# A change to a kernel

A Trainium2 kernel in raw Bass for eight cores. Each change is traced through the code before it is run; then its result is given, and at the end why.

## The inputs

From the reference program:

~~~python
kernel_name = 'mk_seq_postln_d2_jaxref_r8_5086c0'
~~~

The reference program's inputs, by name, type and shape, before any split over the cores:

~~~text
L0_attn_x: float32 [16, 256, 128]
L0_attn_log_A: float32 [128, 32]
L0_attn_B_w: float32 [32, 128]
L0_attn_B_b: float32 [32]
L0_attn_C_w: float32 [32, 128]
L0_attn_C_b: float32 [32]
L0_attn_D_skip: float32 [128]
L0_attn_dt_w: float32 [128, 128]
L0_attn_dt_b: float32 [128]
L0_ffn_w_freq_real: float32 [128, 128]
L0_ffn_w_freq_imag: float32 [128, 128]
L0_ffn_bias: float32 [128]
L1_attn_xk: float32 [4, 128, 128]
L1_attn_xv: float32 [4, 128, 128]
L1_attn_time_decay: float32 [128, 1]
L1_attn_time_first: float32 [128, 1]
L1_attn_time_mix_k: float32 [1, 1, 128]
L1_attn_time_mix_v: float32 [1, 1, 128]
L1_attn_time_mix_r: float32 [1, 1, 128]
L1_attn_Wk: float32 [128, 128]
L1_attn_Wv: float32 [128, 128]
L1_attn_Wr: float32 [128, 128]
L1_attn_Wo: float32 [128, 128]
L1_ffn_w_gate: float32 [352, 128]
L1_ffn_w_up: float32 [352, 128]
L1_ffn_w_down: float32 [128, 352]
~~~

## The kernel

This version passes the check below. Parts that the changes do not touch are left out, as marked.

~~~python
from contextlib import ExitStack
import numpy as np
import concourse.bass as bass
from concourse import mybir
F32 = mybir.dt.float32
BF16 = mybir.dt.bfloat16
I32 = mybir.dt.int32
ALU = mybir.AluOpType
ACT = mybir.ActivationFunctionType
AX = mybir.AxisListType
CORES = 8
P = 128
BATCH, SEQ = 16, 256
NSEQ = BATCH // CORES
T = NSEQ * SEQ
NT = T // P
TPS = SEQ // P
NST = 32
DL = P // NST
NG = P // DL
QD = P // 32
# ... lines 22 to 24 left out
QB = 16
WGU = 2 * NFT * P
WQN = WGU + FF
# ... lines 28 to 30 left out
X_STEPS = 9
LEAD = 3
HALF_DOWN = 1.0 - 2.0 ** -24
# ... lines 34 to 61 stand in the diff
TILES_TO = [s * TPS + t0 + n for s, t0, n in UNITS]
UNIT_OF = [u for u, (_, _, n) in enumerate(UNITS) for _ in range(n)]
# ... lines 64 to 70 stand in the diff
        def sem(name):
# ... lines 72 to 94 stand in the diff
        mfftC = sb("mfftC", [P, P])
        cb_rep = sb("cb_rep", [P, P])
        woc = sb("woc", [P, P])
# ... lines 98 to 103 left out
        wam = sb("wam", [P, WQN // QB])
        wsc = sb("wsc", [P, WQN // QB])
        wri = sb("wri", [P, WQN // QB])
        neg = sb("neg", [P, T])
# ... lines 108 to 116 stand in the diff
        hh = [sb(f"hh{i}", [P, T]) for i in range(NH)]
        pp = [sb(f"pp{i}", [P, T]) for i in range(NH)]
        def both(name, shape, dt=F32):
            return [sb(f"{name}{s}", shape, dt) for s in range(NSEQ)]
        yT = both("yT", [P, SEQ])
        squared = sb("squared", [P, 4, NSEQ, TPS, P])
# ... lines 123 to 157 left out
        hqT = tiles("hqT", [P, len(FCH) * P])
        ss4 = tiles("ss4", [P, 1])
        ve4 = tiles("ve4", [P, 1])
# ... lines 161 to 178 stand in the diff
        y_sb = sem("y_out"); l1_mm = sem("centred_product")
        sq1 = sem("norm1_squares"); rs1 = sem("norm1_rstd"); zc_ok = sem("fourier_rows")
        sq2 = sem("norm2_squares"); rs2 = sem("norm2_rstd"); x2_ok = sem("x2_rows")
        x2_tr = sem("x2_transposed"); x2T_ok = sem("x2_transposed_out")
        k_mm = sem("key_product"); v_mm = sem("value_product"); r_mm = sem("gate_product")
        k_min = sem("key_clamped"); kc_ok = sem("key_exp"); kce_ok = sem("key_first")
        kv_ok = sem("key_value"); kve_ok = sem("key_value_first"); sk_ok = sem("key_scan")
        skv_ok = sem("key_value_scan"); wk_ok = sem("denominator"); wkv_ok = sem("numerator")
        rec_ok = sem("denominator_inverse"); th_ok = sem("gate_tanh"); o1_ok = sem("gated_numerator")
        oT_ok = sem("time_mix"); z3_mm = sem("time_mix_rows")
        sq3 = sem("norm3_squares"); rs3 = sem("norm3_rstd"); x3_ok = sem("x3_rows")
        xq_v = sems("x_quant_vector"); xq_tr = sem("x_quant_transposed"); xqT_ok = sem("x_quant_out")
# ... lines 191 to 194 left out
        def blocks(a):
            return a.rearrange("p (b e) -> p b e", e=QB)
        def spread(s):
            return s.unsqueeze(2).to_broadcast([P, s.shape[1], QB])
        def seqs(a):
            return a.rearrange("p (s t) -> p s t", s=NSEQ)
        def tile(a, i):
            return a[:, i * P:(i + 1) * P]
        def cols(u):
            _, t0, n = UNITS[u]
            return slice(t0 * P, (t0 + n) * P)
# ... lines 206 to 231 stand in the diff
            sp.wait_ge(s_out, 16 * NT)
        @block.gpsimd
        def _(pool):
            nc.gpsimd.memset(nhalf[:, :], -0.5).then_inc(g_prep, 1)
            nc.gpsimd.memset(zeros[:, :], 0.0).then_inc(g_prep, 1)
            for s in range(NSEQ):
                nc.gpsimd.memset(x2T[s][:, 0:1], 0.0).then_inc(g_prep, 1)
                nc.gpsimd.memset(sk[s][:, 0:1], 0.0).then_inc(g_prep, 1)
# ... lines 240 to 257 stand in the diff
                nc.gpsimd.tensor_tensor(seqs(pp[i % NH][:, :]), seqs(hh[i % NH][:, :]), slots(crep, i),
                                        ALU.mult).then_inc(read_g, 1)
            def rsqrt(i, u, squares, done):
                s, t0, n = UNITS[u]
                w = slice(t0, t0 + n)
                pool.wait_ge(squares, TILES_TO[u])
                nc.gpsimd.tensor_scalar(ve[s][:, i, w], ss[s][:, i, w], 1.0 / P, LN_EPS, ALU.mult, ALU.add).then_inc(done, 1)
                pool.wait_ge(done, 2 * u + 1)
                nc.gpsimd.tensor_tensor(rstd[s][:, i, w], ve[s][:, i, w], nhalf[:, w], ALU.pow).then_inc(done, 1)
            def numerator(u):
# ... lines 268 to 270 left out
                nc.gpsimd.tensor_tensor(wkv[s][:, c], kve[s][:, c], skv[s][:, c], ALU.add).then_inc(wkv_ok, 1)
# ... lines 272 to 280 left out
            def requantise_h(t):
# ... lines 282 to 284 left out
                nc.gpsimd.tensor_tensor(blocks(hv[t][:, :]), blocks(hn[t][:, :]), spread(hsc[t][:, :]),
                                        ALU.mult).then_inc(h_g[t], 1)
            def back_on_scales(begin, end):
                c, b = slice(begin, end), slice(begin // QB, end // QB)
                pool.wait_ge(w_steps, 6)
                nc.gpsimd.tensor_tensor(wn[:, c], wn[:, c], wp[:, c], ALU.subtract).then_inc(w_pool, 1)
                pool.wait_ge(w_pool, 4 if begin else 2)
                nc.gpsimd.tensor_tensor(blocks(wq[:, c]), blocks(wn[:, c]), spread(wsc[:, b]), ALU.mult).then_inc(w_pool, 1)
            def rsqrt4(t):
                pool.wait_ge(sq4[t], 1)
                nc.gpsimd.tensor_scalar(ve4[t][:, :], ss4[t][:, :], 1.0 / P, LN_EPS, ALU.mult, ALU.add).then_inc(rs4_ok[t], 1)
                pool.wait_ge(rs4_ok[t], 1)
                nc.gpsimd.tensor_tensor(rs4[t][:, :], ve4[t][:, :], nhalf[:, 0:1], ALU.pow).then_inc(rs4_ok[t], 1)
            for i in range(NI):
# ... lines 299 to 304 stand in the diff
                    rsqrt(0, 0, sq1, rs1)
                if i == N0 + 6:
# ... lines 307 to 332 left out
        def _(act):
            def step(ins, name):
                prepared[name] = len(prepared) + 1
# ... lines 336 to 405 stand in the diff
                    step(nc.scalar.activation(woc[:, :], bank[PREP_BANK][:, 2 * P:3 * P], ACT.Copy, scale=0.5), 'woc')
                if 9 <= g < 12:
                    i = g - 9
                    step(nc.scalar.activation(wmix[:, 2 * i, :], mat[:, W_K + i, :], ACT.Copy,
                                              scale=vec[:, V_MK + i:V_MK + i + 1]), f'mix {2 * i}')
                    step(nc.scalar.activation(wmix[:, 2 * i + 1, :], mat[:, W_K + i, :], ACT.Copy,
                                              scale=cst[:, C_1MK + i:C_1MK + i + 1]), f'mix {2 * i + 1}')
            def gate_up_weights():
                for o, b, name, n in ((wgT, UP_BANK[0], 'wgT', 5), (wuT, G_BANK[0], 'wuT', 6)):
                    act.wait_ge(p_prep, n)
                    step(nc.scalar.activation(o[:, :], bank[b][:, 0:FF], ACT.Copy), name)
# ... lines 417 to 420 left out
            def y_out(u):
                s, c = UNITS[u][0], cols(u)
                act.wait_ge(red_ok, (B0, len(BATCHES))[s])
                nc.scalar.activation(yT[s][:, c], bank[Y_BANK[s]][:, c], ACT.Copy).then_inc(y_sb, 1)
# ... lines 425 to 445 left out
            def key(u):
# ... lines 447 to 450 left out
                nc.scalar.activation(kce[s][:, c], kc[s][:, c], ACT.Identity, bias=cst[:, C_EPS:C_EPS + 1],
                                     scale=cst[:, C_FIRST:C_FIRST + 1]).then_inc(kce_ok, 1)
# ... lines 453 to 465 left out
            def x3_rows(u):
                s = UNITS[u][0]
                act.wait_ge(rs3, 2 * u + 2)
                for k, t in enumerate(tiles_of(u)):
                    nc.scalar.activation(tile(x3[s][:, :], t), tile(bank[A_BANK[u]][:, :], k), ACT.Copy,
                                         scale=rstd[s][:, 2, t:t + 1]).then_inc(x3_ok, 1)
# ... lines 472 to 478 left out
            def h_out(t):
                act.wait_ge(h_tr[t], 1)
                nc.scalar.activation(hqT[t][:, 0:2 * P], bank[UP_BANK[t]][:, 0:2 * P], ACT.Copy).then_inc(hqT_ok[t], 1)
                nc.scalar.activation(hqT[t][0:96, 2 * P:3 * P], bank[UP_BANK[t]][0:96, 2 * P:3 * P], ACT.Copy).then_inc(hqT_ok[t], 1)
            def squares4(t):
                s, i = divmod(t, TPS)
# ... lines 485 to 487 left out
            def out_rows(t):
                act.wait_ge(rs4_ok[t], 2)
# ... lines 490 to 507 stand in the diff
                if i == N0 + 10:
                    x2_rows(0)
# ... lines 510 to 555 left out
            out_rows(2)
            out_rows(3)
# ... lines 558 to 588 stand in the diff
            def scan(i):
                dve.wait_ge(drive_ok, i + 1)
                dve.wait_ge(decay_ok, i + 1)
                if i >= NH:
                    dve.wait_ge(read_g, READ_COUNT[i - NH])
                nc.vector.tensor_tensor_scan(hh[i % NH][:, :], av[i % NB][:, :], bank[U_BANK[i % NU_BANK]][:, :], 0.0,
# ... lines 595 to 601 stand in the diff
                                        ALU.mult).then_inc(read_v, 1)
            def rounded_weights(step):
                if step == 0:
                    dve.wait_ge(w_pool, 1)
                    nc.vector.tensor_single_scalar(wp[:, :].bitcast(I32), wn[:, :].bitcast(I32), EXP_MASK,
                                                   ALU.bitwise_and).then_inc(w_steps, 1)
                if step == 1:
                    dve.wait_ge(w_steps, 4)
                    nc.vector.tensor_scalar(wp[:, :], wp[:, :], 1.0, MAGIC, ALU.max, ALU.mult).then_inc(w_steps, 1)
                if step == 2:
                    dve.wait_ge(w_steps, 5)
                    nc.vector.scalar_tensor_tensor(wn[:, :], wn[:, :], HALF_DOWN, wp[:, :], ALU.mult,
                                                   ALU.add).then_inc(w_steps, 1)
# ... lines 615 to 659 left out
            def quantise_x(u, begin, end):
                s, c = UNITS[u][0], cols(u)
                b = slice(c.start // QB, c.stop // QB)
                for step in range(begin, end):
# ... lines 664 to 667 left out
                    if step == 0:
                        ins = nc.vector.tensor_reduce(xam[s][:, b], blocks(x3[s][:, c]), AX.X, ALU.max,
                                                      apply_absolute_value=True)
# ... lines 671 to 688 left out
            def hidden(t, begin, end):
                for step in range(begin, end):
# ... lines 691 to 695 left out
                    if step == 1:
                        ins = nc.vector.tensor_reduce(ham[t][:, :], blocks(hv[t][:, :]), AX.X, ALU.max,
                                                      apply_absolute_value=True)
# ... lines 699 to 716 left out
            def regrid_h(t):
                dve.wait_ge(h_v[t], 7)
                nc.vector.tensor_tensor(hn[t][:, :], hn[t][:, :], hp[t][:, :], ALU.subtract).then_inc(h_g[t], 1)
            def rescale_h(t):
# ... lines 721 to 727 stand in the diff
            drive(1)
            for i in range(1, NI):
                if i + 1 < NI:
                    drive(i + 1)
# ... lines 732 to 737 stand in the diff
                        read(i)
                if i == N0 + 6:
# ... lines 740 to 786 left out
        def _(pe):
            def mm(o, lhsT, rhs, start=True, stop=True, **kw):
# ... lines 789 to 883 stand in the diff
                    mm(o[:, 2 * P:3 * P], mat[:, W_O, :], mat[:, W_CEN, :]).then_inc(p_prep, 1)
            def gate_up_transposes():
                pe.wait_ge(w_pool, 3)
                pe.wait_ge(x3_ok, TILES_TO[0])
                weights(bank[UP_BANK[0]], [(f, P, wq[0:n, j * P:(j + 1) * P], n) for j, (f, n) in enumerate(FCH)])
                weights(bank[G_BANK[0]], [(f, P, wq[0:n, (NFT + j) * P:(NFT + j + 1) * P], n) for j, (f, n) in enumerate(FCH)])
            def down_transposes():
                pe.wait_ge(w_pool, 5)
# ... lines 892 to 909 left out
            def product(i, o, u, done):
                s, c = UNITS[u][0], cols(u)
                mm(o, wmix[:, 2 * i, :], x2T[s][:, c.start + 1:c.stop + 1], True, False)
                mm(o, wmix[:, 2 * i + 1, :], x2T[s][:, c], False, True).then_inc(done, 1)
# ... lines 914 to 921 left out
            def gate_product(u):
                c = cols(u)
# ... lines 924 to 930 stand in the diff
                for k, t in enumerate(tiles_of(u)):
                    o = tile(bank[A_BANK[u]][:, :], k)
                    mm(o, x2T[s][:, 1 + t * P:1 + (t + 1) * P], mat[:, W_CEN, :], True, False)
# ... lines 934 to 943 left out
            def gate_up(t):
# ... lines 945 to 948 left out
                mm(bank[UP_BANK[t]][:, 0:FF], tile(xqT[s][:, :], i), wuT[:, :]).then_inc(gu_mm[t], 1)
# ... lines 950 to 954 left out
            def down(t):
# ... lines 956 to 958 left out
                mm(o, ident, tile(x3[s][:, :], i), True, False)
                pe.wait_ge(hqT_ok[t], 2)
                for j, (f, n) in enumerate(FCH):
# ... lines 962 to 984 stand in the diff
            keep_warm(4, Y_BANK[1])
            time_mix_rows(0)
            keep_warm(5, Y_BANK[1])
            x2_transpose(1)
            keep_warm(1, Y_BANK[1])
# ... lines 990 to 1022 left out
def constants():
    i = np.arange(P)
    ang = 2.0 * np.pi * ((i[:, None] * i[None, :]) % P) / P
    cos, sin = np.cos(ang), np.sin(ang)
    centre = np.eye(P) - 1.0 / P
# ... lines 1028 to 1038 stand in the diff
    log_a = a("L0_attn_log_A").reshape(QD, NG // QD, DL, NST).transpose(2, 3, 1, 0).reshape(P, NG)
    vecs = np.concatenate([col("L0_attn_dt_b"), rep("L0_attn_B_b"), rep("L0_attn_C_b"), col("L0_attn_D_skip"),
                           col("L1_attn_time_decay"), col("L1_attn_time_first"), col("L1_attn_time_mix_k"),
                           col("L1_attn_time_mix_v"), col("L1_attn_time_mix_r"), col("L0_ffn_bias"), log_a], axis=1)
    slots = {W_ID: ident, W_B: np.tile(a("L0_attn_B_w").T, (1, DL)),
             W_C: np.tile(a("L0_attn_C_w").T, (1, DL)), W_CEN: centre,
             W_FR: a("L0_ffn_w_freq_real"), W_FI: a("L0_ffn_w_freq_imag"), W_COS: cos, W_SIN: sin, W_NSIN: nsin,
             W_K: a("L1_attn_Wk").T, W_V: a("L1_attn_Wv").T, W_R: a("L1_attn_Wr").T, W_O: a("L1_attn_Wo")}
    mats = np.stack([slots[i] for i in range(NW)], axis=1)
    wq = np.zeros((P, WQN), np.float32)
    for i, n in enumerate(("L1_ffn_w_gate", "L1_ffn_w_up")):
# ... lines 1050 to 1068 stand in the diff
~~~

## The check

Each version is built for the chip and then run in the instruction-level simulator with its race detector on. The run must end, and the outputs must be finite and agree with the reference within bounds. A version can fail by a data race, a semaphore race, a deadlock, NaN or inf, wrong values, a read of memory that it has not written, or a refusal by the build. The simulator fills memory that was never written with NaN and refuses most reads of bytes that still belong to an earlier tile. The race detector takes semaphore waits and drains, with what follows from them, as order. Queue order serves between TensorE's matmuls and transposes, except in the row-tile case below; on another engine it does not order a compute instruction's write after an earlier compute instruction's read, whatever the distance. It also counts as data races, when nothing orders them, two engines on one PSUM bank and 32-partition quadrant, reads included; two matmuls from different row tiles of one tiling mode into one bank and quadrant; and two Pool instructions in which different Q7 cores both read or both write the same 16 partitions, the cores being counted from each operand's start partition. A wait on an engine's compute instruction covers its earlier compute instructions. Most reads of SBUF or PSUM bytes last written under another tensor's name are refused, padding included.

## Change 1, to the kernel above

~~~diff
--- before.py
+++ after.py
@@ -34,28 +34,27 @@
 MAGIC = 1.5 * 2.0 ** 22
 (V_DTB, V_BB, V_CB, V_D, V_DECAY, V_FIRST, V_MK, V_MV, V_MR, V_BIAS, V_LOGA) = range(11)
 NV = V_LOGA + NG
+F_DT, F_ID4 = NV, NV + P
+F_X = F_ID4 + 32
 (W_B, W_C, W_ID, W_FR, W_FI, W_COS, W_SIN, W_NSIN, W_K, W_V, W_R, W_O, W_CEN, W_G) = range(14)
 NW = W_CEN + 1
 (C_LAM0, C_FIRST, C_LAM, C_EPS, C_D1, C_1MK, C_1MV, C_1MR) = range(8)
-NF = 4
-NM = 8
+NGL = NG // QD
 NB, NH = 4, 8
-WHOLE = 8
-ITEMS = [[(g, 0), (g, 1)] for g in range(WHOLE)]
-ITEMS += [[(g, s), (g + 1, s)] for s in range(NSEQ) for g in range(WHOLE, NG, 2)]
+ITEMS = [(gl, q, s) for s in range(NSEQ) for gl in range(0, NGL, 2) for q in range(QD)]
 NI = len(ITEMS)
-N0 = NI - (NG - WHOLE) // 2
-BATCHES = [list(range(i, i + 4)) for i in range(0, WHOLE, 4)] + [[i, i + 1] for i in range(WHOLE, NI, 2)]
+N0 = NI // NSEQ
+BATCHES = [list(range(i, i + QD)) for i in range(0, NI, QD)]
 BATCH_OF = [b for b, items in enumerate(BATCHES) for _ in items]
 B0 = BATCH_OF[N0 - 1] + 1
 RED_LAG = 5
-VEC_READS = (3, 5, 7, 24, NI - 1)
+VEC_READS = (NI - 1,)
 READ_COUNT = [sum(j not in VEC_READS for j in range(i + 1)) for i in range(NI)]
 READ_COUNT_V = [sum(j in VEC_READS for j in range(i + 1)) for i in range(NI)]
 DT_BANK, U_BANK = (0, 1), (2, 3, 4)
 Y_BANK = (5, 6)
 NU_BANK = len(U_BANK)
-BC_BANK = (4, 7)
+Z_BANK, B_BC, C_BC = 1, 7, 4
 PREP_BANK = 7
 UNITS = [(0, 0, TPS)] + [(1, t, 1) for t in range(TPS)]
 NU = len(UNITS)
@@ -64,7 +63,7 @@
 A_BANK, B_BANK = (7, 0, 2), (4, 1, 3)
 V_BANK, V_COL = (Y_BANK[0], A_BANK[1], A_BANK[2]), (0, SEQ, SEQ)
 G_BANK, UP_BANK = (7, 4, 0, 2), (5, 6, 1, 3)
-def build(nc, first_in, mats, wq_in, pick_in, out):
+def build(nc, first_in, mats, wq_in, red_in, out):
     with ExitStack() as ctx:
         def sb(name, shape, dt=F32):
             return ctx.enter_context(nc.sbuf_tensor(name, shape, dt))
@@ -72,23 +71,20 @@
             return ctx.enter_context(nc.semaphore(name))
         def sems(name, n=NU):
             return [sem(f"{name}{i}") for i in range(n)]
-        first = sb("first", [P, T + NV + P])
-        xt, vec, w_dt = first[:, 0:T], first[:, T:T + NV], first[:, T + NV:]
+        first = sb("first", [P, F_X + T])
+        vec, w_dt, id4, xt = first[:, 0:NV], first[:, F_DT:F_DT + P], first[:, F_ID4:F_X], first[:, F_X:]
         mat = sb("mat", [P, NW + 1, P])
         ident = mat[:, W_ID, :]
         wq = sb("wq", [P, WQN])
-        pick = sb("pick", [P, 92])
-        id3, red = pick[0:96, 0:32], pick[:, 32:92]
-        idle = sb("idle", [P, SEQ], BF16)
+        red = sb("red", [P, 60])
+        idle = sb("idle", [P, T], BF16)
         cst = sb("cst", [P, 8])
         asc = sb("asc", [P, NG])
         zeros = sb("zeros", [P, SEQ])
         lam_row = sb("lam_row", [P, SEQ])
         nhalf = sb("nhalf", [P, TPS])
         diag = sb("diag", [P, P])
-        sel = sb("sel", [96, NG // QD, DL, NST], BF16)
-        selp = sb("selp", [P, (NM - NF) // QD, QD, DL, NST], BF16)
-        sel32 = sb("sel32", [P, NF // QD, QD, DL, NST])
+        sel = sb("sel", [P, NGL, DL, NST])
         biasb = sb("biasb", [P, P])
         pq = sb("pq", [P, 2, P])
         mfftT = sb("mfftT", [P, P])
@@ -108,9 +104,6 @@
         pos = sb("pos", [P, T])
         dtt = sb("dtt", [P, T])
         uu = sb("uu", [P, T])
-        rest = sb("rest", [P, 2, T])
-        part = sb("part", [P, 2, 3, T], BF16)
-        du3 = sb("du3", [96, 2, QD, T], BF16)
         brep = sb("brep", [P, T])
         crep = sb("crep", [P, T])
         av = [sb(f"av{i}", [P, T]) for i in range(NB)]
@@ -161,18 +154,15 @@
         rs4 = tiles("rs4", [P, 1])
         yo = tiles("yo", [P, P])
         bank = [ctx.enter_context(nc.psum_tensor(f"bank{i}", [P, T], F32)) for i in range(8)]
-        s_first = sem("x_vecs_dt_loaded"); s_bc = sem("bc_weights_identity_loaded")
-        s_sel = sem("selectors_loaded"); s_wq = sem("ffn_weights_loaded"); s_late = sem("late_mats_loaded")
+        s_first = sem("x0_vecs_dt_loaded"); s_bc = sem("bc_weights_loaded"); s_x1 = sem("x1_loaded")
+        s_id = sem("identity_loaded"); s_red = sem("reduction_loaded"); s_wq = sem("ffn_weights_loaded"); s_late = sem("late_mats_loaded")
         s_out = sem("out_stored")
         idle_ok = sem("idle_operand"); g_prep = sem("gpsimd_prep"); a_prep = sem("scalar_prep"); v_prep = sem("vector_prep")
         p_prep = sem("tensor_prep")
-        sel_ok = sem("selectors_gpsimd"); w_steps = sem("weight_quant_vector"); w_pool = sem("weight_quant_gpsimd")
-        dt_mm = sem("dt_product"); b_mm = sem("b_product"); c_mm = sem("c_product")
+        sel_v = sem("selectors_vector"); sel_g = sem("selectors_gpsimd"); w_steps = sem("weight_quant_vector"); w_pool = sem("weight_quant_gpsimd")
+        z_mm = sem("dt_product"); b_mm = sem("b_product"); c_mm = sem("c_product")
         sp_abs = sem("softplus_scalar"); sp_pos = sem("softplus_positive"); dt_ok = sem("dt_ready")
         u_ok = sem("u_ready"); b_ok = sem("b_ready"); c_ok = sem("c_ready")
-        hi_dt = sem("dt_parts_scalar"); hi_u = sem("u_parts_scalar")
-        lo_dt = sem("dt_parts_gpsimd"); lo_u = sem("u_parts_gpsimd")
-        moved = sem("parts_moved")
         dt_sp = sem("dt_spread"); u_sp = sem("u_spread"); decay_ok = sem("decay"); drive_ok = sem("drive")
         state_ok = sem("state"); read_g = sem("read_gpsimd"); read_v = sem("read_vector")
         red_ok = sem("batch_reduced")
@@ -206,26 +196,21 @@
         def tiles_of(u):
             _, t0, n = UNITS[u]
             return range(t0, t0 + n)
+        def seq_cols(s):
+            return slice(s * SEQ, (s + 1) * SEQ)
         def slots(a, i):
-            (_, s0), (_, s1) = ITEMS[i]
-            if s0 != s1:
-                return seqs(a[:, :])
-            return a[:, s0 * SEQ:(s0 + 1) * SEQ].unsqueeze(1).to_broadcast([P, 2, SEQ])
+            return a[:, seq_cols(ITEMS[i][2])].unsqueeze(1).to_broadcast([P, 2, SEQ])
         block = ctx.enter_context(nc.Block())
         prepared = {}
         @block.sync
         def _(sp):
-            sp.dma_start(first[:, :], first_in).then_inc(s_first, 16)
-            sp.dma_start(mat[:, W_B:W_ID + 1, :], mats[:, W_B:W_ID + 1, :]).then_inc(s_bc, 16)
+            sp.dma_start(first[:, 0:F_X + SEQ], first_in[:, 0:F_X + SEQ]).then_inc(s_first, 16)
+            sp.dma_start(mat[:, W_B:W_ID, :], mats[:, W_B:W_ID, :]).then_inc(s_bc, 16)
+            sp.dma_start(first[:, F_X + SEQ:], first_in[:, F_X + SEQ:]).then_inc(s_x1, 16)
+            sp.dma_start(ident, mats[:, W_ID, :]).then_inc(s_id, 16)
+            sp.dma_start(red[:, :], red_in).then_inc(s_red, 16)
             sp.dma_start(wq[:, :], wq_in).then_inc(s_wq, 16)
-            sp.dma_start(pick[:, :], pick_in).then_inc(s_sel, 16)
             sp.dma_start(mat[:, W_FR:NW, :], mats[:, W_FR:NW, :]).then_inc(s_late, 16)
-            for j, (done, u_done) in enumerate(((hi_dt, hi_u), (hi_dt, hi_u), (lo_dt, lo_u))):
-                sp.wait_ge(done, min(j + 1, 2))
-                sp.wait_ge(u_done, min(j + 1, 2))
-                for q in range(QD):
-                    sp.dma_start(du3[32 * j:32 * j + 32, :, q, :],
-                                 part[32 * q:32 * q + 32, :, j, :]).then_inc(moved, 16)
             for t in range(NT):
                 sp.wait_ge(yo_ok[t], 1)
                 sp.dma_start(out[t * P:(t + 1) * P, :], yo[t][:, :]).then_inc(s_out, 16)
@@ -240,18 +225,21 @@
                 nc.gpsimd.memset(skv[s][:, 0:1], 0.0).then_inc(g_prep, 1)
             for a in av:
                 nc.gpsimd.memset(seqs(a[:, :])[:, :, 0:1], 0.0).then_inc(g_prep, 1)
-            pool.wait_ge(s_sel, 16)
-            nc.gpsimd.tensor_scalar(sel[:, :, :, :], id3[:, :].rearrange("p (g d) -> p g d", d=DL).unsqueeze(3)
-                                    .to_broadcast([96, NG // QD, DL, NST]), 1.0, None, ALU.mult).then_inc(sel_ok, 1)
-            for k, (whole, hi, lo) in enumerate(((dtt, hi_dt, lo_dt), (uu, hi_u, lo_u))):
-                pool.wait_ge(hi, 1)
-                nc.gpsimd.tensor_tensor(rest[:, k, :], whole[:, :], part[:, k, 0, :], ALU.subtract).then_inc(lo, 1)
-            for k, (hi, lo) in enumerate(((hi_dt, lo_dt), (hi_u, lo_u))):
-                pool.wait_ge(hi, 2)
-                pool.wait_ge(lo, 1)
-                nc.gpsimd.tensor_tensor(part[:, k, 2, :], rest[:, k, :], part[:, k, 1, :], ALU.subtract).then_inc(lo, 1)
+            pool.wait_ge(s_first, 16)
+            nc.gpsimd.tensor_copy(sel[:, 2:, :, :], id4[:, 2 * DL:].rearrange("p (g d) -> p g d", d=DL).unsqueeze(3)
+                                  .to_broadcast([P, NGL - 2, DL, NST])).then_inc(sel_g, 1)
             pool.wait_ge(c_ok, 1)
+            def second_dt_u():
+                c = seq_cols(1)
+                pool.wait_ge(sp_pos, 2)
+                pool.wait_ge(sp_abs, 6)
+                nc.gpsimd.tensor_tensor(dtt[:, c], pos[:, c], neg[:, c], ALU.add).then_inc(dt_ok, 1)
+                pool.wait_ge(dt_ok, 2)
+                pool.wait_ge(s_x1, 16)
+                nc.gpsimd.tensor_tensor(uu[:, c], dtt[:, c], xt[:, c], ALU.mult).then_inc(u_ok, 1)
             def read(i):
+                if i == N0:
+                    pool.wait_ge(c_ok, 2)
                 pool.wait_ge(state_ok, i + 1)
                 if i >= NH:
                     pool.wait_ge(red_ok, BATCH_OF[i - NH] + 1)
@@ -299,6 +287,8 @@
                 if i not in VEC_READS:
                     read(i)
                 if i == 6:
+                    second_dt_u()
+                if i == 8:
                     pool.wait_ge(w_steps, 3)
                     nc.gpsimd.tensor_tensor(blocks(wn[:, :]), blocks(wq[:, :]), spread(wri[:, :]), ALU.mult).then_inc(w_pool, 1)
                 if i == N0 + 4:
@@ -336,70 +326,69 @@
                 ins.then_inc(a_prep, 1)
             nc.scalar.preload_act_table_set("natural_log_exp_and_others")
             act.wait_ge(s_first, 16)
-            step(nc.scalar.activation(cst[:, C_LAM0:C_LAM0 + 1], vec[:, V_DECAY:V_DECAY + 1], ACT.Exp), 'decay')
-            step(nc.scalar.activation(cst[:, C_FIRST:C_FIRST + 1], vec[:, V_FIRST:V_FIRST + 1], ACT.Exp), 'first')
             step(nc.scalar.activation(asc[:, :], vec[:, V_LOGA:V_LOGA + NG], ACT.Exp), 'minus A')
-            step(nc.scalar.activation(cst[:, C_D1:C_D1 + 1], vec[:, V_D:V_D + 1], ACT.Identity, bias=1.0), 'd plus 1')
-            step(nc.scalar.activation(cst[:, C_1MK:C_1MR + 1], vec[:, V_MK:V_MR + 1], ACT.Identity, scale=-1.0, bias=1.0), '1 - mix')
+            def softplus(s):
+                c = seq_cols(s)
+                z = bank[PREP_BANK if s else Z_BANK][:, 0:SEQ]
+                act.wait_ge(z_mm, s + 1)
+                nc.scalar.activation(neg[:, c], z, ACT.Abs, bias=vec[:, V_DTB:V_DTB + 1]).then_inc(sp_abs, 1)
+                act.wait_ge(sp_abs, 3 * s + 1)
+                nc.scalar.activation(neg[:, c], neg[:, c], ACT.Exp, scale=-1.0).then_inc(sp_abs, 1)
+                act.wait_ge(sp_abs, 3 * s + 2)
+                nc.scalar.activation(neg[:, c], neg[:, c], ACT.Ln, bias=1.0).then_inc(sp_abs, 1)
+            softplus(0)
             act.wait_ge(a_prep, prepared['minus A'])
             step(nc.scalar.activation(asc[:, :], asc[:, :], ACT.Copy, scale=-1.0), 'A')
-            act.wait_ge(dt_mm, 1)
-            nc.scalar.activation(neg[:, :], bank[DT_BANK[0]][:, :], ACT.Abs, bias=vec[:, V_DTB:V_DTB + 1]).then_inc(sp_abs, 1)
-            act.wait_ge(sp_abs, 1)
-            nc.scalar.activation(neg[:, :], neg[:, :], ACT.Exp, scale=-1.0).then_inc(sp_abs, 1)
-            act.wait_ge(sp_abs, 2)
-            nc.scalar.activation(neg[:, :], neg[:, :], ACT.Ln, bias=1.0).then_inc(sp_abs, 1)
-            act.wait_ge(b_mm, 1)
-            nc.scalar.activation(brep[:, :], bank[BC_BANK[0]][:, :], ACT.Identity,
-                                 bias=vec[:, V_BB:V_BB + 1]).then_inc(b_ok, 1)
-            act.wait_ge(c_mm, 1)
-            nc.scalar.activation(crep[:, :], bank[BC_BANK[1]][:, :], ACT.Identity,
-                                 bias=vec[:, V_CB:V_CB + 1]).then_inc(c_ok, 1)
-            act.wait_ge(s_bc, 16)
-            act.wait_ge(a_prep, prepared['d plus 1'])
-            step(nc.scalar.activation(diag[:, :], ident, ACT.Copy, scale=cst[:, C_D1:C_D1 + 1]), 'diag')
+            act.wait_ge(a_prep, prepared['A'])
             def decay(i):
                 act.wait_ge(dt_sp, i + 1)
                 if i >= NB:
                     act.wait_ge(state_ok, i - NB + 1)
-                (g0, s0), (g1, s1) = ITEMS[i]
+                gl, q, _ = ITEMS[i]
                 a, dt = seqs(av[i % NB][:, :]), seqs(bank[DT_BANK[i % 2]][:, :])
-                if g0 == g1:
-                    ins = nc.scalar.activation(a[:, :, 1:SEQ], dt[:, :, 1:SEQ], ACT.Exp, scale=asc[:, g0:g0 + 1])
-                else:
-                    nc.scalar.activation(a[:, 0, 1:SEQ], dt[:, 0, 1:SEQ], ACT.Exp, scale=asc[:, g0:g0 + 1])
-                    ins = nc.scalar.activation(a[:, 1, 1:SEQ], dt[:, 1, 1:SEQ], ACT.Exp, scale=asc[:, g1:g1 + 1])
+                for k in range(2):
+                    g = (gl + k) * QD + q
+                    ins = nc.scalar.activation(a[:, k, 1:SEQ], dt[:, k, 1:SEQ], ACT.Exp, scale=asc[:, g:g + 1])
                 ins.then_inc(decay_ok, 1)
-            def split_high():
-                act.wait_ge(dt_ok, 1)
-                nc.scalar.activation(part[:, 0, 0, :], dtt[:, :], ACT.Copy).then_inc(hi_dt, 1)
-                act.wait_ge(u_ok, 1)
-                nc.scalar.activation(part[:, 1, 0, :], uu[:, :], ACT.Copy).then_inc(hi_u, 1)
-            def split_middle_dt():
-                act.wait_ge(lo_dt, 1)
-                nc.scalar.activation(part[:, 0, 1, :], rest[:, 0, :], ACT.Copy).then_inc(hi_dt, 1)
-            def split_middle_u():
-                act.wait_ge(lo_u, 1)
-                nc.scalar.activation(part[:, 1, 1, :], rest[:, 1, :], ACT.Copy).then_inc(hi_u, 1)
+            def second_b_c():
+                c = seq_cols(1)
+                act.wait_ge(c_mm, 2)
+                nc.scalar.activation(brep[:, c], bank[PREP_BANK][:, 0:SEQ], ACT.Identity,
+                                     bias=vec[:, V_BB:V_BB + 1]).then_inc(b_ok, 1)
+                nc.scalar.activation(crep[:, c], bank[PREP_BANK][:, SEQ:T], ACT.Identity,
+                                     bias=vec[:, V_CB:V_CB + 1]).then_inc(c_ok, 1)
             def prep(g):
+                if g == 1:
+                    step(nc.scalar.activation(cst[:, C_D1:C_D1 + 1], vec[:, V_D:V_D + 1], ACT.Identity, bias=1.0), 'd plus 1')
+                    act.wait_ge(s_id, 16)
+                    act.wait_ge(a_prep, prepared['d plus 1'])
+                    step(nc.scalar.activation(diag[:, :], ident, ACT.Copy, scale=cst[:, C_D1:C_D1 + 1]), 'diag')
+                if g == 2:
+                    step(nc.scalar.activation(cst[:, C_LAM0:C_LAM0 + 1], vec[:, V_DECAY:V_DECAY + 1], ACT.Exp), 'decay')
+                    step(nc.scalar.activation(cst[:, C_FIRST:C_FIRST + 1], vec[:, V_FIRST:V_FIRST + 1], ACT.Exp), 'first')
+                    step(nc.scalar.activation(cst[:, C_1MK:C_1MR + 1], vec[:, V_MK:V_MR + 1], ACT.Identity, scale=-1.0, bias=1.0), '1 - mix')
                 if g == 4:
-                    act.wait_ge(a_prep, prepared['A'])
+                    softplus(1)
+                if g == 7:
+                    second_b_c()
+                if g == 8:
+                    act.wait_ge(a_prep, prepared['decay'])
                     step(nc.scalar.activation(cst[:, C_LAM:C_LAM + 1], cst[:, C_LAM0:C_LAM0 + 1], ACT.Exp, scale=-1.0), 'lam')
                     act.wait_ge(a_prep, prepared['lam'])
                     step(nc.scalar.activation(lam_row[:, :], zeros[:, :], ACT.Identity, bias=cst[:, C_LAM:C_LAM + 1]), 'lam row')
                     step(nc.scalar.activation(cst[:, C_EPS:C_EPS + 1], zeros[:, 0:1], ACT.Copy, bias=K_EPS), 'eps')
                     step(nc.scalar.activation(biasb[:, :], zeros[:, 0:P], ACT.Identity, bias=vec[:, V_BIAS:V_BIAS + 1]), 'bias')
-                if g == 9:
+                if g == 11:
                     act.wait_ge(p_prep, 1)
                     step(nc.scalar.activation(pq[:, :, :], bank[PREP_BANK][:, 0:2 * P].rearrange("p (a b) -> p a b", b=P),
                                               ACT.Copy, scale=1.0 / P), 'pq')
-                if g == 11:
+                if g == 13:
                     act.wait_ge(p_prep, 2)
                     step(nc.scalar.activation(mfftT[:, :], bank[PREP_BANK][:, 0:P], ACT.Copy), 'mfftT')
-                if g == 13:
+                if g == 15:
                     act.wait_ge(p_prep, 3)
                     step(nc.scalar.activation(mfftC[:, :], bank[PREP_BANK][:, 0:P], ACT.Copy), 'mfftC')
-                if g == 15:
+                if g == 17:
                     act.wait_ge(p_prep, 4)
                     step(nc.scalar.activation(mat[:, W_G, :], bank[PREP_BANK][:, 0:P], ACT.Copy), 'G')
                     step(nc.scalar.activation(cb_rep[:, :], bank[PREP_BANK][:, P:2 * P], ACT.Copy), 'cb')
@@ -490,18 +479,12 @@
                 nc.scalar.activation(yo[t][:, :], bank[G_BANK[t]][:, 0:P], ACT.Copy, scale=rs4[t][:, :]).then_inc(yo_ok[t], 1)
             for i in range(NI):
                 decay(i)
-                if i == 0:
-                    split_high()
-                if i == 1:
-                    split_middle_dt()
-                if i == 2:
-                    split_middle_u()
                 if i == N0 - 2:
                     nc.scalar.preload_act_table_set("exp_and_others")
                 prep(i)
-                if i == N0 + 4:
+                if i == N0 + 5:
                     y_out(0)
-                if i == N0 + 5:
+                if i == N0 + 6:
                     squares1(0)
                 if i == N0 + 9:
                     squares2(0)
@@ -558,31 +541,45 @@
         @block.vector
         def _(dve):
             nc.vector.memset(idle[:, :], 0.0).then_inc(idle_ok, 1)
-            dve.wait_ge(s_bc, 16)
-            for gl in range(NF // QD):
-                nc.vector.tensor_copy(sel32[:, gl, :, :, :], ident.rearrange("p (q d) -> p q d", q=QD)[:, :, DL * gl:DL * gl + DL]
-                                      .unsqueeze(3).to_broadcast([P, QD, DL, NST])).then_inc(v_prep, 1)
-            dve.wait_ge(s_wq, 16)
-            nc.vector.tensor_reduce(wam[:, :], blocks(wq[:, :]), AX.X, ALU.max,
-                                    apply_absolute_value=True).then_inc(w_steps, 1)
             dve.wait_ge(s_first, 16)
-            dve.wait_ge(sp_abs, 1)
-            nc.vector.tensor_scalar(pos[:, :], bank[DT_BANK[0]][:, :], vec[:, V_DTB:V_DTB + 1], 0.0,
-                                    ALU.add, ALU.max).then_inc(sp_pos, 1)
-            dve.wait_ge(sp_pos, 1)
-            dve.wait_ge(sp_abs, 3)
-            nc.vector.tensor_tensor(dtt[:, :], pos[:, :], neg[:, :], ALU.add).then_inc(dt_ok, 1)
-            dve.wait_ge(dt_ok, 1)
-            nc.vector.tensor_tensor(uu[:, :], dtt[:, :], xt[:, :], ALU.mult).then_inc(u_ok, 1)
-            dve.wait_ge(w_steps, 1)
-            nc.vector.tensor_scalar(wsc[:, :], wam[:, :], 1.0 / 6.0, 1e-12, ALU.mult, ALU.max).then_inc(w_steps, 1)
-            for gl in range((NM - NF) // QD):
-                nc.vector.tensor_copy(selp[:, gl, :, :, :], ident.rearrange("p (q d) -> p q d", q=QD)
-                                      [:, :, NF + DL * gl:NF + DL * gl + DL]
-                                      .unsqueeze(3).to_broadcast([P, QD, DL, NST])).then_inc(v_prep, 1)
-            dve.wait_ge(w_steps, 2)
-            nc.vector.reciprocal(wri[:, :], wsc[:, :]).then_inc(w_steps, 1)
+            nc.vector.tensor_copy(sel[:, 0:2, :, :], id4[:, 0:2 * DL].rearrange("p (g d) -> p g d", d=DL).unsqueeze(3)
+                                  .to_broadcast([P, 2, DL, NST])).then_inc(sel_v, 1)
+            def positive(s):
+                c = seq_cols(s)
+                dve.wait_ge(sp_abs, 3 * s + 1)
+                nc.vector.tensor_scalar(pos[:, c], bank[PREP_BANK if s else Z_BANK][:, 0:SEQ], vec[:, V_DTB:V_DTB + 1], 0.0,
+                                        ALU.add, ALU.max).then_inc(sp_pos, 1)
+            def first_b_c():
+                c = seq_cols(0)
+                dve.wait_ge(b_mm, 1)
+                nc.vector.tensor_scalar(brep[:, c], bank[B_BC][:, 0:SEQ], vec[:, V_BB:V_BB + 1], None,
+                                        ALU.add).then_inc(b_ok, 1)
+                dve.wait_ge(c_mm, 1)
+                nc.vector.tensor_scalar(crep[:, c], bank[C_BC][:, 0:SEQ], vec[:, V_CB:V_CB + 1], None,
+                                        ALU.add).then_inc(c_ok, 1)
+            def first_dt_u():
+                c = seq_cols(0)
+                dve.wait_ge(sp_pos, 1)
+                dve.wait_ge(sp_abs, 3)
+                nc.vector.tensor_tensor(dtt[:, c], pos[:, c], neg[:, c], ALU.add).then_inc(dt_ok, 1)
+                dve.wait_ge(dt_ok, 1)
+                nc.vector.tensor_tensor(uu[:, c], dtt[:, c], xt[:, c], ALU.mult).then_inc(u_ok, 1)
+            def weight_scales():
+                dve.wait_ge(s_wq, 16)
+                nc.vector.tensor_reduce(wam[:, :], blocks(wq[:, :]), AX.X, ALU.max,
+                                        apply_absolute_value=True).then_inc(w_steps, 1)
+                dve.wait_ge(w_steps, 1)
+                nc.vector.tensor_scalar(wsc[:, :], wam[:, :], 1.0 / 6.0, 1e-12, ALU.mult, ALU.max).then_inc(w_steps, 1)
+                dve.wait_ge(w_steps, 2)
+                nc.vector.reciprocal(wri[:, :], wsc[:, :]).then_inc(w_steps, 1)
+            positive(0)
+            first_b_c()
+            first_dt_u()
             def drive(i):
+                if i == 0:
+                    dve.wait_ge(b_ok, 1)
+                if i == N0:
+                    dve.wait_ge(b_ok, 2)
                 dve.wait_ge(u_sp, i + 1)
                 driven = seqs(bank[U_BANK[i % NU_BANK]][:, :])
                 nc.vector.tensor_tensor(driven, driven, slots(brep, i), ALU.mult).then_inc(drive_ok, 1)
@@ -595,7 +592,7 @@
                                              ALU.mult, ALU.add).then_inc(state_ok, 1)
             def read(i):
                 dve.wait_ge(state_ok, i + 1)
-                dve.wait_ge(c_ok, 1)
+                dve.wait_ge(c_ok, 1 if i < N0 else 2)
                 if i >= NH:
                     dve.wait_ge(red_ok, BATCH_OF[i - NH] + 1)
                 nc.vector.tensor_tensor(seqs(pp[i % NH][:, :]), seqs(hh[i % NH][:, :]), slots(crep, i),
@@ -721,7 +718,6 @@
                 dve.wait_ge(h_g[t], 2)
                 nc.vector.tensor_tensor(blocks(hv[t][:, :]), blocks(hn[t][:, :]), spread(hsc[t][:, :]),
                                         ALU.mult).then_inc(h_g[t], 1)
-            dve.wait_ge(b_ok, 1)
             dve.wait_ge(g_prep, 2 + 3 * NSEQ + NB)
             drive(0)
             scan(0)
@@ -732,6 +728,10 @@
                 scan(i)
                 if i - 1 in VEC_READS:
                     read(i - 1)
+                if i == 4:
+                    weight_scales()
+                if i == 5:
+                    positive(1)
                 if i == NI - 1:
                     clamp(0)
                     if i in VEC_READS:
@@ -789,95 +789,102 @@
                 return nc.tensor.matmul(o, lhsT, rhs, start=start, stop=stop, **kw)
             pe.wait_ge(idle_ok, 1)
             for _ in range(11):
-                mm(bank[Y_BANK[0]][:, 0:SEQ], idle[:, 0:P], idle[:, :])
+                mm(bank[Y_BANK[0]][:, 0:SEQ], idle[:, 0:P], idle[:, 0:SEQ])
             pe.wait_ge(s_first, 16)
-            mm(bank[DT_BANK[0]][:, :], w_dt, xt[:, :]).then_inc(dt_mm, 1)
+            mm(bank[Z_BANK][:, 0:SEQ], w_dt, xt[:, seq_cols(0)]).then_inc(z_mm, 1)
             pe.wait_ge(s_bc, 16)
-            mm(bank[BC_BANK[0]][:, :], mat[:, W_B, :], xt[:, :]).then_inc(b_mm, 1)
-            mm(bank[BC_BANK[1]][:, :], mat[:, W_C, :], xt[:, :]).then_inc(c_mm, 1)
-            def spread_to(o, i, src, each, parts):
-                (g0, s0), (g1, s1) = ITEMS[i]
-                if g0 == g1:
-                    gl, q = divmod(g0, QD)
-                    if g0 < NF:
-                        return mm(o[:, :], sel32[32*q:32*q+32, gl, q, :, :].rearrange("p d n -> p (d n)"), src[32*q:32*q+32, :])
-                    if g0 < NM:
-                        for j in range(3):
-                            ins = mm(o[:, :], selp[:, gl - NF // QD, q, :, :].rearrange("p d n -> p (d n)"), each[:, j, :],
-                                     j == 0, j == 2)
-                        return ins
-                    return mm(o[:, :], sel[:, gl, :, :].rearrange("p d n -> p (d n)"), parts[:, q, :])
-                for k, (g, s) in enumerate(ITEMS[i]):
-                    gl, q = divmod(g, QD)
-                    ins = mm(o[:, k * SEQ:(k + 1) * SEQ], sel[:, gl, :, :].rearrange("p d n -> p (d n)"),
-                             parts[:, q, s * SEQ:(s + 1) * SEQ])
-                return ins
+            mm(bank[B_BC][:, 0:SEQ], mat[:, W_B, :], xt[:, seq_cols(0)]).then_inc(b_mm, 1)
+            mm(bank[C_BC][:, 0:SEQ], mat[:, W_C, :], xt[:, seq_cols(0)]).then_inc(c_mm, 1)
+            def spread_to(o, src, i, k):
+                gl, q, s = ITEMS[i]
+                rows = slice(32 * q, 32 * q + 32)
+                return mm(o[:, k * SEQ:(k + 1) * SEQ], sel[rows, gl + k, :, :].rearrange("p d n -> p (d n)"),
+                          src[rows, seq_cols(s)])
+            def spread_dt(i, k):
+                if k == 0:
+                    if i % N0 == 0:
+                        pe.wait_ge(dt_ok, 1 + i // N0)
+                    if i == 1:
+                        pe.wait_ge(sp_pos, 1)
+                    if i == QD:
+                        pe.wait_ge(sel_g, 1)
+                    if i >= 2:
+                        pe.wait_ge(decay_ok, i - 1)
+                ins = spread_to(bank[DT_BANK[i % 2]], dtt, i, k)
+                if k == 1:
+                    ins.then_inc(dt_sp, 1)
+            def spread_u(i, k):
+                if k == 0:
+                    if i % N0 == 0:
+                        pe.wait_ge(u_ok, 1 + i // N0)
+                    if i == U_BANK.index(C_BC):
+                        pe.wait_ge(c_ok, 1)
+                    if i >= NU_BANK:
+                        pe.wait_ge(state_ok, i - NU_BANK + 1)
+                ins = spread_to(bank[U_BANK[i % NU_BANK]], uu, i, k)
+                if k == 1:
+                    ins.then_inc(u_sp, 1)
             def spread_item(i):
-                if i == 0:
-                    pe.wait_ge(dt_ok, 1)
-                    pe.wait_ge(v_prep, NF // QD)
-                if i == 1:
-                    pe.wait_ge(sp_pos, 1)
-                if i == NF:
-                    for done in (hi_dt, hi_u, lo_dt, lo_u):
-                        pe.wait_ge(done, 2)
-                    pe.wait_ge(v_prep, NF // QD + (NM - NF) // QD)
-                if i == NM:
-                    pe.wait_ge(moved, 16 * 3 * QD)
-                    pe.wait_ge(sel_ok, 1)
-                if i >= 2:
-                    pe.wait_ge(decay_ok, i - 1)
-                spread_to(bank[DT_BANK[i % 2]], i, dtt, part[:, 0, :, :], du3[:, 0, :, :]).then_inc(dt_sp, 1)
-                if i == 0:
-                    pe.wait_ge(u_ok, 1)
-                if i == NU_BANK - 1:
-                    pe.wait_ge(b_ok, 1)
-                if i >= NU_BANK:
-                    pe.wait_ge(state_ok, i - NU_BANK + 1)
-                if i >= N0 + 2:
-                    keep_warm(2, U_BANK[i % NU_BANK])
-                spread_to(bank[U_BANK[i % NU_BANK]], i, uu, part[:, 1, :, :], du3[:, 1, :, :]).then_inc(u_sp, 1)
+                for k in range(2):
+                    spread_u(i, k)
+                    if i + 1 < NI:
+                        spread_dt(i + 1, k)
             def skip():
                 pe.wait_ge(a_prep, prepared['diag'])
+                pe.wait_ge(s_x1, 16)
                 for s in range(NSEQ):
                     mm(bank[Y_BANK[s]][:, 0:SEQ], diag[:, :], xt[:, s * SEQ:(s + 1) * SEQ], True, False,
                        skip_group_check=True)
-            def reduce_batch(b):
+            def reduce_batch(b, k):
                 last = BATCHES[b][-1]
-                pe.wait_ge(read_g, READ_COUNT[last])
-                if READ_COUNT_V[last]:
-                    pe.wait_ge(read_v, READ_COUNT_V[last])
-                for s in range(NSEQ):
-                    for i in BATCHES[b]:
-                        for k, (g, si) in enumerate(ITEMS[i]):
-                            if si == s:
-                                gl, q = divmod(g, QD)
-                                ins = mm(bank[Y_BANK[s]][32 * q:32 * q + 32, 0:SEQ], red[:, 28 - 4 * gl:60 - 4 * gl],
-                                         pp[i % NH][:, k * SEQ:(k + 1) * SEQ], False, gl == NG // QD - 1,
-                                         skip_group_check=True)
-                ins.then_inc(red_ok, 1)
+                if b == 0 and k == 0:
+                    pe.wait_ge(s_red, 16)
+                if k == 0:
+                    pe.wait_ge(read_g, READ_COUNT[last])
+                    if READ_COUNT_V[last]:
+                        pe.wait_ge(read_v, READ_COUNT_V[last])
+                for i in BATCHES[b]:
+                    gl, q, s = ITEMS[i]
+                    ins = mm(bank[Y_BANK[s]][32 * q:32 * q + 32, 0:SEQ], red[:, 28 - 4 * (gl + k):60 - 4 * (gl + k)],
+                             pp[i % NH][:, k * SEQ:(k + 1) * SEQ], False, gl + k == NGL - 1, skip_group_check=True)
+                if k == 1:
+                    ins.then_inc(red_ok, 1)
+            def second_dt():
+                pe.wait_ge(s_x1, 16)
+                pe.wait_ge(b_ok, 1)
+                mm(bank[PREP_BANK][:, 0:SEQ], w_dt, xt[:, seq_cols(1)]).then_inc(z_mm, 1)
+            def second_b_c():
+                pe.wait_ge(sp_abs, 4)
+                pe.wait_ge(sp_pos, 2)
+                mm(bank[PREP_BANK][:, 0:SEQ], mat[:, W_B, :], xt[:, seq_cols(1)]).then_inc(b_mm, 1)
+                mm(bank[PREP_BANK][:, SEQ:T], mat[:, W_C, :], xt[:, seq_cols(1)]).then_inc(c_mm, 1)
             def weights(o, parts, by=ident):
                 for at, n, src, m in parts:
                     ins = mm(o[0:n, at:at + m], src, by[0:m, 0:m])
                 ins.then_inc(p_prep, 1)
             def prep(g):
                 o = bank[PREP_BANK]
-                if g == 8:
+                if g == 3:
+                    second_dt()
+                if g == 6:
+                    second_b_c()
+                if g == 10:
                     pe.wait_ge(s_late, 16)
-                    pe.wait_ge(c_ok, 1)
+                    pe.wait_ge(s_id, 16)
+                    pe.wait_ge(c_ok, 2)
                     mm(o[:, 0:P], mat[:, W_FR, :], mat[:, W_COS, :], True, False)
                     mm(o[:, 0:P], mat[:, W_FI, :], mat[:, W_SIN, :], False, True)
                     mm(o[:, P:2 * P], mat[:, W_FI, :], mat[:, W_COS, :], True, False)
                     mm(o[:, P:2 * P], mat[:, W_FR, :], mat[:, W_NSIN, :], False, True).then_inc(p_prep, 1)
-                if g == 10:
+                if g == 12:
                     pe.wait_ge(a_prep, prepared['pq'])
                     mm(o[:, 0:P], mat[:, W_COS, :], pq[:, 0, :], True, False)
                     mm(o[:, 0:P], mat[:, W_NSIN, :], pq[:, 1, :], False, False)
                     mm(o[:, 0:P], ident, ident, False, True).then_inc(p_prep, 1)
-                if g == 12:
+                if g == 14:
                     pe.wait_ge(a_prep, prepared['mfftT'])
                     mm(o[:, 0:P], mfftT[:, :], mat[:, W_CEN, :]).then_inc(p_prep, 1)
-                if g == 14:
+                if g == 16:
                     pe.wait_ge(a_prep, prepared['mfftC'])
                     mm(o[:, 0:P], mat[:, W_CEN, :], mfftC[:, :])
                     mm(o[:, P:2 * P], biasb[:, :], mat[:, W_CEN, :])
@@ -924,7 +931,7 @@
                 product(2, bank[B_BANK[u]][:, 0:c.stop - c.start], u, r_mm)
             def keep_warm(n, b):
                 for _ in range(n):
-                    mm(bank[b][:, :], sel[:, 0, :, :].rearrange("p d n -> p (d n)"), du3[:, 0, 0, :])
+                    mm(bank[b][:, :], idle[:, 0:P], idle[:, :])
             def time_mix_rows(u):
                 s = UNITS[u][0]
                 pe.wait_ge(kv_ok, u + 1)
@@ -962,23 +969,25 @@
                     ins = mm(o, hqT[t][0:n, j * P:(j + 1) * P], wdT[0:n, j, :], False, j == len(FCH) - 1)
                 ins.then_inc(z4_mm[t], 1)
             summed = 0
+            pe.wait_ge(sel_v, 1)
+            for k in range(2):
+                spread_dt(0, k)
             for i in range(NI):
                 spread_item(i)
                 if i == 3:
                     skip()
                 prep(i)
-                if i == N0 + 2:
+                while summed < 2 * len(BATCHES) and BATCHES[summed // 2][-1] + RED_LAG + summed % 2 <= i:
+                    reduce_batch(summed // 2, summed % 2)
+                    summed += 1
+                if i == N0 + 6:
                     pe.wait_ge(a_prep, prepared['woc'])
-                while summed < len(BATCHES) and BATCHES[summed][-1] + RED_LAG <= i:
-                    reduce_batch(summed)
-                    summed += 1
-                if i == N0 + 5:
                     centred(0)
             x2_transpose(0)
             key_product(0)
             value_product(0)
-            for b in range(summed, len(BATCHES)):
-                reduce_batch(b)
+            for b in range(summed, 2 * len(BATCHES)):
+                reduce_batch(b // 2, b % 2)
             gate_product(0)
             centred(1)
             centred(2)
@@ -1028,11 +1037,11 @@
     red = np.zeros((DL, NST, 60), np.float32)
     for dl in range(DL):
         red[dl, :, 28 + dl] = 1.0
-    id3 = np.tile(np.eye(32, dtype=np.float32), (3, 1))
+    id4 = np.tile(np.eye(32, dtype=np.float32), (QD, 1))
     f = lambda a: a.astype(np.float32)
-    return f(np.eye(P)), f(centre), f(cos), f(sin), f(-sin), id3, red.reshape(P, 60)
+    return f(np.eye(P)), f(centre), f(cos), f(sin), f(-sin), id4, red.reshape(P, 60)
 def layout(v):
-    ident, centre, cos, sin, nsin, id3, red = constants()
+    ident, centre, cos, sin, nsin, id4, red = constants()
     a = lambda n: np.asarray(v[n])
     col = lambda n: a(n).reshape(-1, 1)
     rep = lambda n: np.tile(a(n).reshape(-1, 1), (DL, 1))
@@ -1050,19 +1059,17 @@
         for j, (f, m) in enumerate(FCH):
             wq[0:m, (i * NFT + j) * P:(i * NFT + j + 1) * P] = a(n)[f:f + m]
     wq[:, WGU:] = a("L1_ffn_w_down")
-    pick = np.zeros((P, 92), np.float32)
-    pick[0:96, 0:32], pick[:, 32:] = id3, red
-    return {"mats": mats, "wq": wq, "pick": pick}, np.concatenate([vecs, a("L0_attn_dt_w").T], axis=1)
+    return {"mats": mats, "wq": wq, "red": red}, np.concatenate([vecs, a("L0_attn_dt_w").T, id4], axis=1)
 def kernel(**inputs):
     import concourse.bacc as bacc
     from concourse.bass_utils import run_bass_kernel_spmd
     nc = bacc.Bacc("TRN2", target_bir_lowering=False, num_devices=CORES)
     x = np.asarray(inputs["L0_attn_x"]).reshape(CORES, T, P)
     shared, vecs_dt = layout(inputs)
-    maps = [{"in_" + n: np.ascontiguousarray(v) for n, v in dict(shared, first=np.concatenate([x[c].T, vecs_dt], axis=1)).items()}
+    maps = [{"in_" + n: np.ascontiguousarray(v) for n, v in dict(shared, first=np.concatenate([vecs_dt, x[c].T], axis=1)).items()}
             for c in range(CORES)]
     ins = {n: nc.dram_tensor(n, v.shape, mybir.dt.from_np(v.dtype), kind="ExternalInput").ap() for n, v in maps[0].items()}
     out = nc.dram_tensor("out_rows", (T, P), F32, kind="ExternalOutput").ap()
-    build(nc, ins["in_first"], ins["in_mats"], ins["in_wq"], ins["in_pick"], out)
+    build(nc, ins["in_first"], ins["in_mats"], ins["in_wq"], ins["in_red"], out)
     r = run_bass_kernel_spmd(nc, maps, core_ids=list(range(CORES)))
     return np.concatenate([r.results[c]["out_rows"] for c in range(CORES)]).reshape(BATCH, SEQ, P)
~~~

### Trace

1. Hunks in order.
 - Constants: `ITEMS` is now (gl, q, s). `NGL`=8, `NI`=4·4·2=32, `N0`=16. There are 8 batches of 4, `B0`=4, and `VEC_READS`=(31,). Banks are `Z_BANK`=1, `B_BC`=7, `C_BC`=4.
 - Buffers: `first` is re-laid, `red` replaces `pick`, `idle` widens to T, one fp32 `sel` replaces three selectors, and `rest`, `part`, `du3` go.
 - Semaphores: `s_x1`, `s_id`, `s_red`, `sel_v`, `sel_g`, `z_mm` are new. The split and move semaphores go.
 - SP: x is loaded in two halves, with separate identity and reduction loads.
 - Pool: `sel[:, 2:]` copy and `second_dt_u` at i=6; the weight step moves to i=8.
 - ACT: `softplus(s)`, `second_b_c`, and the `prep` stages re-timed (lam 4→8, pq 9→11, mfftT 11→13, mfftC 13→15, G 15→17). `y_out` and `squares1` are each re-timed.
 - DVE: `positive`, `first_b_c`, `first_dt_u`, `weight_scales`.
 - PE: 32-row spreads interleaved per half, half-batch reductions, `second_dt`, `second_b_c`, `prep` re-timed (8→10, and so on).
 - Host: `id4` is packed in `first`; the other inputs match.

2. Selectors. DVE writes `sel[:, 0:2]` after `s_first`, and Pool writes `sel[:, 2:]`, columns 8 to 31 = 6·4. PE waits `sel_v` 1 before item 0. Items 0–3 use gl 0 and 1. Item 4 uses gl 2 and 3, and `spread_dt(4, 0)` waits `sel_g` 1 ahead of `spread_u(4)`. Every read is covered.

3. Do spreads from different row tiles meet in one bank? Items i and i+2 share a DT bank with different q. `spread_dt(i, 0)` waits `decay_ok` i−1, so decay of item i−2, which itself waited on that item's `dt_sp`, is done. U banks recur every 3, with `state_ok` i−2 between. Both halves of one item share one row tile. For item 1, bank 1 held z, and `sp_pos` 1 (itself after `sp_abs` 1) frees it. For item 2, bank 4 held C, and `c_ok` 1 frees it. This is ordered by semaphores.

4. Bank 7 in the first half. B for sequence 0 is read by DVE (`b_ok` 1), and `second_dt` waits `b_ok` 1 and `s_x1`. ACT Abs (`sp_abs` 4) precedes DVE `positive(1)`, which waits `sp_abs` 4. `second_b_c` on PE waits `sp_abs` 4 and `sp_pos` 2. ACT reads both halves after `c_mm` 2. `prep(10)` waits `c_ok` 2. No two engines overlap there.

5. Can mixed increments of `dt_ok`, `u_ok`, `b_ok` or `c_ok` race? DVE gives the first of each before `positive(1)`. Pool's second pair follows `sp_pos` 2. ACT's second pair follows `c_mm` 2, which PE issues after `sp_pos` 2. A wait on an engine's compute instruction covers its earlier compute instructions, so the order is fixed.

6. Deadlock trips. DVE i=5 needs `u_sp` 7 from PE item 6, which needs `decay_ok` 6. ACT reaches decay(5) after `softplus(1)`, whose `z_mm` 2 came at PE `prep(3)`. PE `prep(6)` waits `sp_pos` 2, and DVE supplies it without PE item 7. Pool read(8) needs `red_ok` 1. PE gives that at i=9 (3+5+1), needing `state_ok` 7 and `decay_ok` 9, neither held up by Pool read(8). At the middle, `y_out(0)` at ACT 21 needs `red_ok` 4, given at PE 21, which needs `decay_ok` 21 = decay(20). `centred(0)` at PE 22 then has its `y_sb`. At the end, batches 6 and 7 are reduced after the loop. No cycle appears in the printed lines.

7. ACT `prep` same-engine reads. Steps number: minus A 1, A 2, d plus 1 3, diag 4, decay 5, first 6, 1 − mix 7, lam 8. The `wmix` scale reads `cst[:, C_1MK + i]` at g=9. At g=8 ACT waited `prepared['lam']`=8, which covers step 7. The scalar operands are ordered.

8. What orders the other `wmix` operand, `mat[:, W_K + i, :]`? W_K is slot 8, written by `sp.dma_start(mat[:, W_FR:NW, :], ...)` with `s_late`. The unchanged lines are `if 9 <= g < 12:` with `i = g - 9`, and no wait. Before the change, ACT at g=9 first ran `act.wait_ge(p_prep, 1)`. PE gave `p_prep` 1 at its `prep(8)` after `pe.wait_ge(s_late, 16)`. That wait carried the DMA's order to ACT.

9. After the change, `act.wait_ge(p_prep, 1)` stands at g=11, and PE's `s_late` wait at its g=10. At ACT g=9, the mix reads slot 8 (W_K). ACT's waits so far are `s_first`, `z_mm`, `sp_abs`, `a_prep`, `s_id`, `c_mm` 2, `dt_sp` up to 10 and `state_ok` up to 6. Do any of these carry `s_late`? `dt_sp` 10 comes from `spread_dt(9)` inside PE item 8. `state_ok` 6 comes from DVE scan(5), behind waits on `g_prep`, `s_wq` and the PE's early products. None follows PE's `prep(10)`.

10. At g=10, the mix reads slot 9 (W_V). decay(10) waits `dt_sp` 11, incremented in PE item 9, which is still before `prep(10)`. It too is unordered. At g=11, `p_prep` 1 is waited first, so W_R is covered.

11. Could an earlier DMA wait imply the late one? `s_wq` belongs to the load issued before it on the SP queue. The Trainium skill's DMA page states that a DMA's completion semaphore says its data landed only at its full increment, and that placing DMAs on one queue is no substitute. So `s_wq` says nothing of the mats. The DMA probably lands in time, so the bytes may be right, but the pair of accesses has no order.

12. Other moved waits. `zeros` at ACT g=8 is covered through `state_ok` after DVE's `g_prep` wait. `diag` waits `s_id`. `skip` waits `s_x1`. `reduce_batch(0, 0)` waits `s_red`. `keep_warm` now reads `idle`, written under `idle_ok`.

13. Weighing. The one fault found is the missing order between the `s_late` DMA's write of `mat` slots 8 and 9 and ACT's `mix 0` to `mix 3` reads. It holds on every schedule as a missing edge, since no unseen line stands between the `woc` step and those reads. A NaN or unwritten read would come only if the DMA were very late, so the race detector is expected to report a data race first.

Verdict before the run: it fails with a data race (chance of passing: 4 in 100).

### Result

The version failed with a data race.

~~~text
RaceCondition: Single-core race (core 0)
READ(mat) without proper synchronization with prior op WRITE(mat) that updates late_mats_loaded to 16, but this READ only waited on late_mats_loaded >= 0. The prior op is SDMA packets on HWDGE queue of SP (qSPDynamicHW) engines 0,1,2,3,4,5,6,7,8,9,10,11,12,13,14,15 (#6 on engine 0).
Prior Instruction I-58 :  SP DMACopy out=[dt.float32@mat_set+384:[[1792, 128], [1, 1280]]] in=[dt.float32@in_mats_set+384:[[1664, 128], [1, 1280]]] queue=qSPDynamicHW mode=Copy oob_is_err=True cce_op=AluOpType.bypass single_packet=False ant_dge_precooked=True  update:S[late_mats_loaded]+=16
Current Instruction I-349 : ACT Activation out=[dt.float32@wmix_set:[[768, 128], [1, 128]]] in=[dt.float32@mat_set+1024:[[1792, 128], [1, 128]], 0, dt.float32@first_set+6:[[714, 128], [1, 1]], 0] func=ActivationFunctionType.Copy  update:S[scalar_prep]++1
~~~

## Trying a fix

Steps 8 to 11 found this: I-349 writes `wmix` from `mat` at offset 1024, slot 8, `W_K`, so it is `mix 0`, unordered after I-58, whose completion adds 16 to `late_mats_loaded`. ACT's own wait on `s_late`, placed before the mixes, supplies that order for slots 8 and 9.

~~~diff
--- before.py
+++ after.py
@@ -395,4 +395,5 @@
                     step(nc.scalar.activation(woc[:, :], bank[PREP_BANK][:, 2 * P:3 * P], ACT.Copy, scale=0.5), 'woc')
                 if 9 <= g < 12:
+                    act.wait_ge(s_late, 16)
                     i = g - 9
                     step(nc.scalar.activation(wmix[:, 2 * i, :], mat[:, W_K + i, :], ACT.Copy,
~~~

Each mix now starts only after the full count of 16 from the late load, so all its matrix reads are ordered. The load sits on the SP queue before any `yo_ok` wait and needs nothing from ACT, so the wait closes no cycle. No step number or `a_prep` count moves. The remaining risk is a second race or a deadlock in the re-timed middle, at left-out lines, which the first report hid; steps 2 to 7 and 12 make that unlikely. Chance of passing: 88 in 100.

The patched version passed the check.

The run confirms that the wait on `s_late` closes the reported race and that no second fault shows under the check; the patched version was not run on a chip. The patch cures the fault. It keeps the whole change and holds ACT at g=9 until the late load has landed. The same wait at g=10 and g=11 is redundant, since the first covers ACT's later reads.

## Why change 1 failed

The rule, from the Trainium skill's DMA page: a DMA's completion semaphore shows that its data landed only at its full increment, and placing DMAs on one queue is no substitute for waiting on it.

Before the change the order came second-hand: PE waited `s_late` in `prep(8)` and then gave `p_prep` 1, for which ACT waited at g=9 just ahead of the mixes.

On a chip the failing version has the same missing order, and a late load would feed `wmix` whatever those slots held before.

The trace in hindsight. The forecast before the change's run was right. Steps 8 and 9 decided it, and they hold: they found the lost `p_prep` 1 wait and the unordered slot 8 read. Step 10's slot 9 read has the same gap by the code, though the message does not name it; the wait at g=9 covers it too.

Step 6 holds on a recount: PE item 6 issues `spread_dt(7, 0)`, which waits `decay_ok` 6, between `spread_u(6, 0)` and `spread_u(6, 1)`, and the latter gives `u_sp` 7. The patched version's pass agrees that there is no deadlock under the check.

To carry over. When a change re-times stages on one engine, list every later read that a moved wait used to cover, and check that blocks left at their old stage still follow a wait that leads back to the load's own semaphore.
